# A change to a kernel

A Trainium2 kernel in raw Bass for eight cores. Each change is traced through the code before it is run; then its result is given, and at the end why.

## The inputs

From the reference program:

~~~python
kernel_name = 'mk_cond_seq_d1_seqx_r2_7b0f0c'
~~~

The reference program's inputs, by name, type and shape, before any split over the cores:

~~~text
x: float32 [2, 2048, 512]
cond_1024: float32 [2, 512]
L0_cond_ln1_w: float32 [512]
L0_cond_ln1_b: float32 [512]
L0_cond_ln2_w: float32 [512]
L0_cond_ln2_b: float32 [512]
L0_cond_ada_w: float32 [512, 3072]
L0_cond_ada_b: float32 [3072]
L0_cond_qkv_w: float32 [512, 1536]
L0_cond_qkv_b: float32 [1536]
L0_cond_proj_w: float32 [512, 512]
L0_cond_proj_b: float32 [512]
L0_cond_fc1_w: float32 [512, 2048]
L0_cond_fc1_b: float32 [2048]
L0_cond_fc2_w: float32 [2048, 512]
L0_cond_fc2_b: float32 [512]
~~~

## The kernel

This version passes the check below. Parts that the changes do not touch are left out, as marked.

~~~python
from contextlib import ExitStack
import numpy as np
import concourse.bass as bass
from concourse import mybir
F32 = mybir.dt.float32
F32R = mybir.dt.float32r
ALU = mybir.AluOpType
ACT = mybir.ActivationFunctionType
AX_X = mybir.AxisListType.X
NCORES = 8
P = 128
B, L, D = 2, 2048, 512
H, HD = 16, 32
FF = 4 * D
LN_EPS = 1e-5
KT = D // P
FT = FF // P
PER_ROW = NCORES // B
CH = L // PER_ROW
NCH = L // CH
TT = CH // P
HG = P // HD
NG = H // HG
NKT = L // P
SCALE = 1.0 / float(np.sqrt(np.float32(HD)))
NADA = 6
STACK = 3 * HD
C_COND, C_LN1W, C_LN1B, C_LN2W, C_LN2B = 0, 4, 8, 12, 16
C_ADAB = 20
C_QKVB = C_ADAB + NADA * KT
C_FC1B = C_QKVB + 3 * KT
N_COLS = C_FC1B + FT
OUT = []
# ... lines 34 to 42 left out
U = {item: u for u, item in enumerate(OUT)}
FIRST = [U[("k", c, 0)] for c in range(NCH)] + [len(OUT)]
KQ = [item for item in OUT if item[0] in "kq"]
NBANK = 3
NST = 3
# ... lines 48 to 52 left out
RING = 4
LAG = 2
PAIRS, QUADS = NKT // 2, NKT // 4
LAST = NG - 1
EARLY = 4
def split_terms(a_hi, a_lo, b_hi, b_lo):
    return ((a_hi, b_hi), (a_hi, b_lo), (a_lo, b_hi))
# ... lines 60 to 64 left out
def maxima_in_phase1(u):
    counts = [n for chunk in MX_INSIDE for n in chunk]
    at = sum(counts[:u])
# ... lines 68 to 97 left out
def build(nc, ins, out):
    with ExitStack() as ctx:
        def sb(name, shape, dt=F32):
            return ctx.enter_context(nc.sbuf_tensor(name, shape, dt))
        def sem(name):
            return ctx.enter_context(nc.semaphore(name))
        k_dram = nc.dram_tensor("k_dram", [NG, 2, P, L], F32)
        q_dram = nc.dram_tensor("q_dram", [NG, 2, P, CH], F32)
        rec_dram = nc.dram_tensor("rec_dram", [HG, CH], F32)
        ident = sb("ident", [P, P])
        pick4 = sb("pick4", [P, P])
        ones = sb("ones", [P, HD])
        minus_half = sb("minus_half", [P, 1])
        scrap = sb("scrap", [P, 2])
        cols = sb("cols", [P, N_COLS])
        expc, den, rden, silu = sb("expc", [P, KT]), sb("den", [P, KT]), sb("rden", [P, KT]), sb("silu", [P, KT])
        silu_rep = sb("silu_rep", [P, KT, HD])
# ... lines 115 to 120 stand in the diff
        mrow = sb("mrow", [MXQ, P], F32R)
        den_flat, rec_flat = sb("den_flat", [P, HG * CH // P]), sb("rec_flat", [P, HG * CH // P])
        gates = sb("gates", [P, 2, D])
        W = [P, KT, D]
        full = [STACK + 1, HG, L]
        r = overlay(nc, ctx, "stack_a", [("ks0", full, F32R)],
                    [("wp_raw", W, F32), ("wp_hi", W, F32R), ("a_hi", W, F32R), ("xres", [P, TT, D], F32)],
                    [("wp_lo", W, F32R), ("wp_hi_", W, F32R), ("bp_bc", [P, D], F32)],
# ... lines 129 to 149 stand in the diff
                     + [("aT", [P, NG, CH], F32), ("rec", [P, CH], F32)],
                     [(f"w1_raw{n}", W, F32) for n in (1, 2, 3)] + [("h2_hi", W, F32R)]
                     + [(f"w1_hi{n}", W, F32R) for n in (1, 2, 3)] + [("h2_lo", W, F32R)] + [("a_lo", [P, NG, CH], F32R)],
                     [(f"w1_lo{n}", W, F32R) for n in (1, 2, 3)])
        ks, vs, qs = [r["ks0"], r["ks1"]], r["vs"], [r[f"qs{n}"] for n in range(3)]
        w_raw = [r[f"w{n}_raw"] for n in "kqv"]
        w_hi = [r[f"w{n}_hi"] for n in "kqv"]
# ... lines 157 to 163 stand in the diff
        wp_raw, wp_hi, wp_lo, xres, bp_bc, b2_bc = r["wp_raw"], r["wp_hi"], r["wp_lo"], r["xres"], r["bp_bc"], rec
        w1_raw, w1_hi, w1_lo = ([r[f"w1_{h}{n}"] for n in range(4)] for h in ("raw", "hi", "lo"))
        w2_raw, w2_hi, w2_lo = ([r[f"w2_{h}{n}"] for n in range(4)] for h in ("raw", "hi", "lo"))
# ... lines 167 to 169 left out
        bank = [ctx.enter_context(nc.psum_tensor(f"bank{n}", [P, CH], F32)) for n in range(8)]
        mx_ps, ring_ps = bank[0:3], bank[3:6]
        tr_ps = [b[:, :].rearrange("p (k t) -> p k t", k=KT) for b in bank[6:8]]
        tr_first = tr_ps + [b[:, :].rearrange("p (k t) -> p k t", k=KT) for b in (mx_ps[2], ring_ps[2])]
# ... lines 174 to 179 left out
        w_loaded = [None] + [sem(f"w_loaded{n}") for n in (1, 2)]
        wk_loaded = [sem(f"wk_loaded{n}") for n in range(2)]
        x_loaded = [sem(f"x_loaded{n}") for n in range(2)]
        k_stored = [sem(f"k_stored{n}") for n in range(NG)]
        q_stored = [sem(f"q_stored{n}") for n in range(NG)]
        k_loaded = [[sem(f"k_loaded{g}_{n}") for n in range(NCH)] for g in range(NG)]
        q_loaded = [sem(f"q_loaded{n}") for n in range(NG)]
        ones_copied = sem("ones_copied")
        m_loaded = [sem(f"m_loaded{n}") for n in range(NG)]
        tail_loaded, wp_loaded, b2_loaded = sem("tail_loaded"), sem("wp_loaded"), sem("b2_loaded")
        w1_loaded = [sem(f"w1_loaded{n}") for n in range(4)]
        w2_loaded = [sem(f"w2_loaded{n}") for n in range(4)]
        out_stored = sem("out_stored")
        zeroed, pick_zeroed, consts_set, ident_done, ones_set = sem("zeroed"), sem("pick_zeroed"), sem("consts_set"), sem("ident_done"), sem("ones_set")
# ... lines 194 to 203 stand in the diff
        s_full, exp_done, values_done, sums_done = sem("s_full"), sem("exp_done"), sem("values_done"), sem("sums_done")
        pool_pairs = sem("pool_pairs")
        o_copied, den_copied, rec_done, norm_done = sem("o_copied"), sem("den_copied"), sem("rec_done"), sem("norm_done")
        den_spread, rec_stored, rec_loaded, den_turned, rec_spread, rec_turned = sem("den_spread"), sem("rec_stored"), sem("rec_loaded"), sem("den_turned"), sem("rec_spread"), sem("rec_turned")
        wp_gated, wp_hi_done, wp_lo_done, res_biased = sem("wp_gated"), sem("wp_hi_done"), sem("wp_lo_done"), sem("res_biased")
        w1_hi_done, w1_lo_done = sem("w1_hi_done"), sem("w1_lo_done")
        w2_gated, w2_hi_done, w2_lo_done = sem("w2_gated"), sem("w2_hi_done"), sem("w2_lo_done")
        a_hi_done, a_hi_tiles, a_lo_done = sem("a_hi_done"), sem("a_hi_tiles"), sem("a_lo_done")
        proj_full, x1_done, xm_done, xm_turned, h32m_done = sem("proj_full"), sem("x1_done"), sem("xm_done"), sem("xm_turned"), sem("h32m_done")
        h2_hi_done, h2_done, f_full, g32_done, g_hi_done, g_done = (sem(n) for n in ("h2_hi_done", "h2_done", "f_full", "g32_done", "g_hi_done", "g_done"))
# ... lines 214 to 216 left out
        def stored(n):
            kind, c, g = KQ[n]
# ... lines 219 to 226 left out
        def turn_bank(n):
            return tr_first[n] if n < TT else tr_ps[n % 2]
# ... lines 229 to 242 left out
        def _(sp):
# ... lines 244 to 247 left out
            def load_ada(n):
                sp.dma_start(ada[n][:, :, :], ins["ada_w"][n].rearrange("(k p) n -> p k n", p=P)).then_inc(ada_loaded[n], 16)
            def load_wk(n):
                half = slice(2 * n, 2 * n + 2)
                sp.dma_start(w_raw[0][:, half, :], ins["qkv_w"].rearrange("(k p) n -> p k n", p=P)[:, half, D:2 * D]).then_inc(wk_loaded[n], 16)
            def stage_out(n, u):
                kind, c, g = KQ[n]
                sp.wait_ge(*freed(u))
                dst = k_dram[g, :, :, c * CH:(c + 1) * CH] if kind == "k" else q_dram[g, :, :, :]
# ... lines 257 to 267 left out
            def store_max(s):
                sp.wait_ge(mx_free, turn_use(s) + 1)
                sp.dma_start(qs[s % 3][STACK:STACK + 1, :, :].bitcast(F32).rearrange("o j (q p) -> o (j q) p", p=P),
                             mrow[:, :].bitcast(F32)).then_inc(m_loaded[s], 16)
            def invert(s):
                sp.wait_ge(den_copied, s + 1)
                sp.dma_start(den_flat[:, :], rec[0:P:HD, :].rearrange("j (r q) -> j r q", r=HD)).then_inc(den_spread, 16)
                sp.wait_ge(rec_done, s + 1)
                sp.dma_start(rec_dram[:, :].rearrange("j (r q) -> (j r) q", r=HD), rec_flat[:, :]).then_inc(rec_stored, 16)
                sp.wait_ge(rec_stored, 16 * (s + 1))
# ... lines 278 to 288 stand in the diff
            for n, piece in enumerate((2, 5)):
# ... lines 290 to 295 stand in the diff
                if kind in "kq":
                    stage_out(KQ.index((kind, c, i)), u)
                if late:
                    late()
                    late = None
                if kind == "k" and i == 0:
# ... lines 302 to 307 left out
                if c + 2 < NCH and tile_at(pos) in (4, 8):
                    load_x(2 * (c + 2) + tile_at(pos) // 8)
                if c == 0 and pos == 9:
                    sp.wait_ge(out_full, U[("q", 0, NG - 1)] + 1)
                    load_ada(2)
                    load_ada(3)
                if c == 1 and pos in (8, 11):
                    n = 4 + (pos == 11)
                    sp.wait_ge(out_full, U[("part", 1, n - 2)] + 1)
                    load_ada(n)
# ... lines 318 to 324 stand in the diff
                if s >= 1:
                    invert(s - 1)
                for c in range(NCH):
                    if c == NCH - 1:
                        store_max(s + 1)
                    sp.wait_ge(s_full, HG * (NKT * s + TT * (c + 1)))
# ... lines 331 to 349 left out
            for n in range(1, 4):
                load_w1(n)
                load_w2(n)
                if n == 1:
                    sp.wait_ge(norm_done, LAST + TT)
                    sp.dma_start(b2_bc[:, :], ins["fc2_b"][None, :].to_broadcast([P, D])).then_inc(b2_loaded, 16)
            for k in range(TT):
                sp.wait_ge(out_done, k + 1)
                sp.dma_start(out_v[:, k, :], xres[:, k, :]).then_inc(out_stored, 16)
            sp.wait_ge(out_stored, 16 * TT)
        @block.gpsimd
        def _(pool):
            nc.gpsimd.memset(ident[:, :], 0.0).then_inc(zeroed, 1)
            nc.gpsimd.memset(minus_half[:, :], -0.5).then_inc(consts_set, 1)
            pool.wait_ge(zeroed, 1)
# ... lines 365 to 383 stand in the diff
                    if paired(s, p):
                        for j in range(HG):
                            add_pair(pool, s, p, j)
            for k in range(TT):
# ... lines 388 to 398 stand in the diff
                last.then_inc(sem_, 1)
# ... lines 400 to 406 stand in the diff
            def maximum(s, k):
                c, j, q = k // MXQ, k // TT % HG, k % TT
                if k == 0:
                    pe.wait_ge(q_loaded[s], 48)
                if j == 0 and q == 0:
                    pe.wait_ge(k_loaded[s][c], 48)
                n = max_use(s, k)
                if n >= NBANK:
                    pe.wait_ge(mx_free, n - NBANK + 1)
                nc.tensor.matmul(mx_ps[n % NBANK][:, :], qs[s % 3][0:STACK, j, q * P:(q + 1) * P],
                                 ks[s % 2][0:STACK, j, c * CH:(c + 1) * CH], start=True, stop=True).then_inc(mx_full, 1)
            def turn_max(s):
                n = turn_use(s)
                pe.wait_ge(m16_done, s + 1)
                pe.wait_ge(mx_free, n - NBANK + 1)
                nc.tensor.transpose(mx_ps[n % NBANK][0:MXQ, 0:P], m16[:, :], ident[:, :]).then_inc(mx_full, 1)
            def output(u):
                kind, c, i = OUT[u]
                dst = ring_ps[u % NBANK]
                if u >= NBANK:
                    pe.wait_ge(*freed(u - NBANK))
                if kind == "part":
# ... lines 429 to 437 left out
                else:
# ... lines 439 to 446 left out
                    for k in range(KT):
                        h_hi, h_lo = hT_hi[c % 2][:, k, :], hT_lo[c % 2][:, k, :]
                        if kind == "v":
                            tok = slice(i * P, (i + 1) * P)
# ... lines 451 to 454 left out
                        for lhs, rhs in terms:
                            last = nc.tensor.matmul(dst[:, :], lhs, rhs, start=(n == 0), stop=(n == 3 * KT - 1))
                            n += 1
                            if n == 3 * KT:
                                last.then_inc(out_full, 1)
                            if n == first:
                                turn_max(0)
                            while given < len(inner) * (n - first) // (3 * KT - first):
                                maximum(*inner[given])
                                given += 1
# ... lines 465 to 499 stand in the diff
                    transposes(TT * (c + 1) + at // 2)
            def score(s, kt, j):
                n = HG * (NKT * s + kt) + j
                m = n - HG * NKT * LAST
                if m >= 2 * NBANK:
                    pe.wait_ge(exp_done, n - 2 * NBANK + 1)
                elif m >= NBANK:
                    pe.wait_ge(mx_free, turn_use(LAST) + 1)
                elif n < NBANK:
# ... lines 509 to 515 left out
            def values(s, kt):
# ... lines 517 to 519 left out
                for j in range(HG):
                    f = slice(s * P + j * HD, s * P + (j + 1) * HD)
                    last = nc.tensor.matmul(o_ps[j * HD:(j + 1) * HD, :], vs[:, kt, f], prob[kt % RING][:, j, :],
                                            start=(kt == 0), stop=(kt == NKT - 1))
                last.then_inc(values_done, 1)
            def key_sums(s, p, ends):
# ... lines 526 to 528 left out
                for j in range(HG):
                    last = nc.tensor.matmul(den_ps[j * HD:(j + 1) * HD, :], ones[:, :], pair[pair_slot(s, p)][:, j, :],
# ... lines 531 to 533 left out
            def direct_sums(kt):
                if kt == FIRST_DIRECT:
                    pe.wait_ge(den_copied, LAST)
                for j in range(HG):
                    last = nc.tensor.matmul(den_ps[j * HD:(j + 1) * HD, :], ones[:, :], prob[kt % RING][:, j, :],
# ... lines 539 to 546 left out
            def narrow(s, kt):
# ... lines 548 to 555 left out
                for p in range(PAIRS):
# ... lines 557 to 560 left out
                    if s == LAST and p in LAST_PAIRS and LAST_PAIR_AT[p] == kt:
                        key_sums(s, p, False)
            def proj(k, g):
                tok = slice(k * P, (k + 1) * P)
                for n, (lhs, rhs) in enumerate(split_terms(a_hi[:, g, tok], a_lo[:, g, tok], wp_hi[:, g, :], wp_lo[:, g, :])):
                    last = nc.tensor.matmul(proj_ps[k][:, :], lhs, rhs, start=(g == 0 and n == 0), stop=(g == LAST and n == 2))
                return last
            for s in range(NG):
                pe.wait_ge(m_loaded[s], 16)
                if s == 1:
                    pe.wait_ge(ones_copied, 16)
                if s == 0:
                    pe.wait_ge(ones_set, 1)
                    pe.wait_ge(consts_set, 2)
                for kt in range(NKT):
                    todo = maxima_in_step(s, kt)
                    turning = s + 1 < NG and kt == TURN_AT
                    for j in range(HG):
                        part_j = todo[len(todo) * j // HG:len(todo) * (j + 1) // HG] if not turning else todo if j == HG - 1 else []
# ... lines 580 to 591 left out
            def turn_den():
                pe.wait_ge(den_copied, NG)
                for q in range(TT):
                    last = nc.tensor.transpose(den_turn[:, q, :], rec[:, q * P:(q + 1) * P], ident[:, :])
                last.then_inc(den_turned, 1)
            def turn_rec():
                pe.wait_ge(rec_spread, 1)
                for q in range(TT):
                    last = nc.tensor.transpose(rec_ps[:, q * P:(q + 1) * P], rec[:, q * P:(q + 1) * P], ident[:, :])
# ... lines 601 to 604 left out
            def turn_m(k):
# ... lines 606 to 610 left out
                for j in range(KT):
                    last = nc.tensor.transpose(tr_ps[k % 2][:, j, :], xm[k % 2][:, j * P:(j + 1) * P], ident[:, :])
# ... lines 613 to 616 left out
            def fc1(f, half=None):
                if half is None:
# ... lines 619 to 621 left out
                    tok = slice(0, CH)
                else:
                    tok = slice(half * CH // 2, (half + 1) * CH // 2)
                n, at = f // 4, slice(f % 4 * P, (f % 4 + 1) * P)
                for k in range(KT):
                    for m, (lhs, rhs) in enumerate(split_terms(w1_hi[n][:, k, at], w1_lo[n][:, k, at], h2_hi[:, k, tok], h2_lo[:, k, tok])):
                        last = nc.tensor.matmul(f_bank(f)[:, tok], lhs, rhs, start=(k == 0 and m == 0), stop=(k == KT - 1 and m == 2))
                if half != 0:
                    last.then_inc(f_full, 1)
            def fc2(f):
# ... lines 632 to 637 left out
                for k in range(TT):
                    tok = slice(k * P, (k + 1) * P)
                    for m, (lhs, rhs) in enumerate(split_terms(g_hi[f % 3][:, tok], g_lo[f % 3][:, tok], w2_hi[f // 4][:, f % 4, :], w2_lo[f // 4][:, f % 4, :])):
                        last = nc.tensor.matmul(acc_ps[k][:, :], lhs, rhs, start=(f == 0 and m == 0), stop=(f == FT - 1 and m == 2))
# ... lines 642 to 681 left out
            pe.wait_ge(h2_done, TT)
# ... lines 683 to 686 left out
                fc2(f - EARLY)
            for f in range(FT - EARLY, FT):
# ... lines 689 to 722 stand in the diff
                    n = KQ.index((kind, c, i))
# ... lines 724 to 731 stand in the diff
                elif kind == "part":
                    act.wait_ge(out_full, u + 1)
                    nc.scalar.activation(part[:, i % 2, :], src[:, :], ACT.Copy).then_inc(out_free[u % NBANK], 1)
# ... lines 735 to 741 stand in the diff
                if n >= RING:
                    act.wait_ge(values_done, n - RING + 1)
                    if paired((n - RING) // NKT, (n - RING) % NKT // 2):
                        act.wait_ge(*pair_added((n - RING) // NKT, (n - RING) % NKT // 2, j))
                nc.scalar.activation(prob[kt % RING][:, j, :], score_bank(HG * n + j)[:, :], ACT.Exp, scale=SCALE).then_inc(exp_done, 1)
            def copy_outputs(s):
                act.wait_ge(values_done, NKT * (s + 1))
                nc.scalar.activation(aT[:, s, :], o_ps[:, :], ACT.Copy).then_inc(o_copied, 1)
# ... lines 750 to 759 left out
            for s in range(NG):
                for kt in range(NKT):
# ... lines 762 to 766 left out
                            copy_denominators(s - 1)
            copy_outputs(LAST)
# ... lines 769 to 776 stand in the diff
                    act.wait_ge(values_done, NKT * NG)
                nc.scalar.activation(w2_hi[n][:, :, :], w2_raw[n][:, :, :], ACT.Copy).then_inc(w2_hi_done, 1)
            def upper_m(k):
# ... lines 780 to 782 left out
                for j in range(KT):
                    last = nc.scalar.activation(h32m[k % 2][:, j, :], tr_ps[k % 2][:, j, :], ACT.Identity,
                                                bias=mod_b[:, 1, j:j + 1], scale=mod_w[:, 1, j:j + 1])
# ... lines 786 to 796 left out
            for f in range(FT):
# ... lines 798 to 800 left out
                nc.scalar.activation(g32[f % 2][:, :], f_bank(f)[:, :], ACT.Gelu_apprx_tanh,
                                     bias=cols[:, C_FC1B + f:C_FC1B + f + 1]).then_inc(g32_done, 1)
# ... lines 803 to 807 left out
        def _(dve):
            def tile_stats(n, x, slot):
# ... lines 810 to 814 left out
                nc.vector.tensor_scalar(var_eps[:, slot:slot + 1], mv[:, slot, 1:2], LN_EPS, None, ALU.add).then_inc(eps_done, 1)
            def x_stats(n):
                dve.wait_ge(x_loaded[n // 2 % 2], 16 * (n // 4 + 1))
                tile_stats(n, x_in[n // 2 % 2][:, n % 2, :], n % TT)
            def normalise(n):
                dve.wait_ge(rstd_done, n + 1)
                if n >= 2:
                    dve.wait_ge(turned, n - 1)
# ... lines 823 to 847 stand in the diff
                dve.wait_ge(mx_full, n + 1)
                nc.vector.tensor_reduce(mpart[:, jq, c:c + 1], mx_ps[n % NBANK][:, :], AX_X, ALU.max).then_inc(mx_free, 1)
# ... lines 850 to 860 left out
            for k in range(KT):
                nc.vector.memset(pick4[k * HD:k * HD + 1, :], 1.0).then_inc(pick_done, 1)
            dve.wait_ge(cols_loaded, 16)
            dve.wait_ge(expc_done, 1)
            nc.vector.tensor_scalar(den[:, :], expc[:, :], 1.0, None, ALU.add).then_inc(den_done, 1)
            dve.wait_ge(den_done, 1)
            nc.vector.reciprocal(rden[:, :], den[:, :]).then_inc(rden_done, 1)
            dve.wait_ge(rden_done, 1)
            nc.vector.tensor_tensor(silu[:, :], cols[:, C_COND:C_COND + KT], rden[:, :], ALU.mult).then_inc(silu_done, 1)
# ... lines 870 to 895 stand in the diff
                nxt = TT * (c + 1) + at // 2
                with_tile = c + 1 < NCH and at % 2 == 0
                if with_tile and 0 <= at < 8:
                    x_stats(nxt)
# ... lines 900 to 902 left out
                    maximum(*m)
                if (0, MX - 1) in maxima_in_phase1(u):
# ... lines 905 to 913 stand in the diff
                    if i in (2, 5):
                        dve.wait_ge(bc_loaded, 32)
                        nc.vector.tensor_tensor(gates[:, i // 3, :], src[:, :], gates[:, i // 3, :], ALU.add).then_inc(out_free[b], 1)
                    else:
# ... lines 918 to 930 stand in the diff
            def late_work():
                def gate_wp():
                    dve.wait_ge(wp_loaded, 16)
                    nc.vector.tensor_tensor(wp_raw[:, :, :], wp_raw[:, :, :], gates[:, 0:1, :].to_broadcast([P, KT, D]), ALU.mult).then_inc(wp_gated, 1)
                def gate_bias():
                    dve.wait_ge(tail_loaded, 32)
                    nc.vector.tensor_tensor(bp_bc[:, :], bp_bc[:, :], gates[:, 0, :], ALU.mult).then_inc(res_biased, 1)
# ... lines 938 to 943 left out
                def wp_lower():
                    dve.wait_ge(wp_hi_done, 1)
                    nc.vector.tensor_tensor(wp_lo[:, :, :], wp_raw[:, :, :], wp_hi[:, :, :].bitcast(F32), ALU.subtract).then_inc(wp_lo_done, 1)
                def w1_upper():
                    dve.wait_ge(w1_loaded[0], 16)
                    nc.vector.tensor_copy(w1_hi[0][:, :, :], w1_raw[0][:, :, :]).then_inc(w1_hi_done, 1)
                def w1_lower():
# ... lines 951 to 962 stand in the diff
            late = late_work()
            for s in range(NG):
                for kt in range(NKT):
# ... lines 966 to 970 left out
                    if s >= 1:
                        if kt == RECIP_AT:
                            reciprocals(s - 1)
                        if kt == NORM_AT:
                            dve.wait_ge(rec_loaded, 16 * s)
                            dve.wait_ge(o_copied, s)
                            nc.vector.tensor_tensor(aT[:, s - 1, :], aT[:, s - 1, :], rec[:, :], ALU.mult).then_inc(norm_done, 1)
                    if s == LAST:
                        for work in late.get(kt, ()):
                            work()
            def normalise_a(k):
# ... lines 982 to 990 stand in the diff
                dve.wait_ge(res_biased, 2)
                nc.vector.tensor_tensor(xres[:, k, :], proj_ps[k][:, :], xres[:, k, :], ALU.add).then_inc(x1_done, 1)
                dve.wait_ge(x1_done, k + 1)
                tile_stats(NKT + k, xres[:, k, :], k)
            def normalise_m(k):
                dve.wait_ge(rstd_done, NKT + k + 1)
                if k >= 2:
                    dve.wait_ge(xm_turned, k - 1)
                nc.vector.tensor_scalar(xm[k % 2][:, :], xres[:, k, :], mv[:, k, 0:1], rstd[:, k:k + 1], ALU.subtract, ALU.mult).then_inc(xm_done, 1)
            def split_m(k):
                tok = slice(k * P, (k + 1) * P)
# ... lines 1002 to 1079 left out
def kernel(x, cond_1024, **layer):
# ... lines 1081 to 1087 left out
    for core in range(NCORES):
        b, at = core // PER_ROW, core % PER_ROW * CH
# ... lines 1090 to 1100 left out
~~~

## The check

Each version is built for the chip and then run in the instruction-level simulator with its race detector on. The run must end, and the outputs must be finite and agree with the reference within bounds. A version can fail by a data race, a semaphore race, a deadlock, NaN or inf, wrong values, a read of memory that it has not written, or a refusal by the build. The simulator fills memory that was never written with NaN and refuses most reads of bytes that still belong to an earlier tile.

## Change 1, to the kernel above

~~~diff
--- before.py
+++ after.py
@@ -115,6 +115,7 @@
         mod = sb("mod", [P, 4, KT])
         mod_t = sb("mod_t", [P, 2, KT])
         mod_w, mod_b = sb("mod_w", [P, 2, KT]), sb("mod_b", [P, 2, KT])
+        mod_b_rep, qkv_b = sb("mod_b_rep", [P, KT, HD]), sb("qkv_b", [P, 3 * KT])
         stats, mv = sb("stats", [P, TT, 6]), sb("mv", [P, TT, 2])
         var_eps, rstd = sb("var_eps", [P, TT]), sb("rstd", [P, TT])
         mpart, m16 = sb("mpart", [P, MXQ, NCH]), sb("m16", [P, MXQ])
@@ -129,21 +130,20 @@
                     [(f"g_hi{n}", [P, CH], F32R) for n in range(3)] + [(f"g_lo{n}", [P, CH], F32R) for n in range(3)]
                     + [(f"g32_{n}", [P, CH], F32) for n in range(2)])
         r |= overlay(nc, ctx, "stack_b", [("ks1", full, F32R)],
-                     [("wk_raw", W, F32), ("wk_hi", W, F32R), ("wq_raw", W, F32), ("wq_hi", W, F32R)],
-                     [("wk_lo", W, F32R), ("wk_hi_", W, F32R), ("wq_lo", W, F32R)],
+                     [("wk_lo", W, F32R), ("wk_hi", W, F32R), ("wq_raw", W, F32), ("wq_hi", W, F32R)],
+                     [("wk_sp2", [P, 2, KT, D], F32), ("wq_lo", W, F32R)],
                      [("wk_sp", [P, 2, KT, D], F32), ("ada2", W, F32), ("ada3", W, F32)],
                      [(f"w2_raw{n}", W, F32) for n in range(4)], [(f"w2_lo{n}", W, F32R) for n in range(4)])
         r |= overlay(nc, ctx, "values", [("vs", [P, NKT, D], F32)], [(f"w2_hi{n}", W, F32R) for n in range(4)])
         r |= overlay(nc, ctx, "query_stacks", [(f"qs{n}", [STACK + 1, HG, CH], F32R) for n in range(3)],
                      [("xm0", [P, D], F32), ("xm1", [P, D], F32), ("h32m0", W[:2] + [P], F32), ("h32m1", W[:2] + [P], F32),
                       ("w1_raw0", W, F32), ("w1_hi0", W, F32R)],
-                     [("qs0_sp", W, F32), ("w1_lo0", W, F32R)])
-        tile = [P, KT, P]
+                     [("qs0_sp", W, F32), ("w1_lo0", W, F32R)], [("qs01_sp", [P, 2, KT, D], F32), ("wk_raw", W, F32)])
         r |= overlay(nc, ctx, "work",
                      [("wv_raw", W, F32), ("wv_hi", W, F32R)]
                      + [(f"hT_{h}{n}", W, F32R) for n in range(2) for h in ("hi", "lo")]
                      + [(f"x_in{n}", [P, 2, D], F32) for n in range(2)] + [(f"xn{n}", [P, D], F32) for n in range(2)]
-                     + [(f"h32_{n}", tile, F32) for n in range(2)] + [(f"st{n}", [P, 2, CH], F32R) for n in range(NST)]
+                     + [(f"st{n}", [P, 2, CH], F32R) for n in range(NST)]
                      + [("part", [P, 2, D], F32)],
                      [("wv_lo", W, F32R), ("wv_sp", W, F32), ("hT_sp", W, F32), ("hT_sp2", W, F32), ("ada0", W, F32), ("ada1", W, F32)],
                      [(f"prob{n}", [P, HG, CH], F32) for n in range(RING)] + [(f"pair{n}", [P, HG, CH], F32) for n in range(4)]
@@ -157,7 +157,7 @@
         w_lo = [r[f"w{n}_lo"] for n in "kqv"]
         ada = [r["ada0"], r["ada1"], r["ada2"], r["ada3"], r["ada2"], r["ada3"]]
         hT_hi, hT_lo = [r["hT_hi0"], r["hT_hi1"]], [r["hT_lo0"], r["hT_lo1"]]
-        x_in, xn, h32 = [r["x_in0"], r["x_in1"]], [r["xn0"], r["xn1"]], [r["h32_0"], r["h32_1"]]
+        x_in, xn = [r["x_in0"], r["x_in1"]], [r["xn0"], r["xn1"]]
         st, part = [r[f"st{n}"] for n in range(NST)], r["part"]
         prob, pair = [r[f"prob{n}"] for n in range(RING)], [r[f"pair{n}"] for n in range(4)]
         aT, a_hi, a_lo, rec = r["aT"], r["a_hi"], r["a_lo"], r["rec"]
@@ -194,10 +194,10 @@
         expc_done, den_done, rden_done, silu_done, rep_done, pick_done = (sem(f"{n}_done") for n in ("expc", "den", "rden", "silu", "rep", "pick"))
         part_full, part_done, col_full, col_done = sem("part_full"), sem("part_done"), sem("col_full"), sem("col_done")
         mod_tmp, mod_done = sem("mod_tmp"), sem("mod_done")
-        wk_hi_done = [sem(f"wk_hi_done{n}") for n in range(2)]
-        wk_lo_done, w_hi_done, w_lo_done = (sem(n) for n in ("wk_lo_done", "w_hi_done", "w_lo_done"))
+        wk_hi_done, wk_lo_done, w_hi_done, w_lo_done = (sem(n) for n in ("wk_hi_done", "wk_lo_done", "w_hi_done", "w_lo_done"))
+        b_rep_done, qkv_b_done = sem("b_rep_done"), sem("qkv_b_done")
         stats_done, mv_done, eps_done, rstd_done = sem("stats_done"), sem("mv_done"), sem("eps_done"), sem("rstd_done")
-        xn_done, turned, h32_done, hT_hi_done, hT_done = sem("xn_done"), sem("turned"), sem("h32_done"), sem("hT_hi_done"), sem("hT_done")
+        xn_done, turned, hT_hi_done, hT_done = sem("xn_done"), sem("turned"), sem("hT_hi_done"), sem("hT_done")
         out_full, hi_done = sem("out_full"), sem("hi_done")
         out_free = [sem(f"out_free{n}") for n in range(NBANK)]
         mx_full, mx_free, m16_done = sem("mx_full"), sem("mx_free"), sem("m16_done")
@@ -278,11 +278,11 @@
                 sp.dma_start(rec[:, :], rec_dram[:, None, :].to_broadcast([HG, HD, CH])).then_inc(rec_loaded, 16)
             sp.dma_start(cols[:, :], ins["cols"]).then_inc(cols_loaded, 16)
             load_x(0)
-            load_ada(0)
             load_ada(1)
             load_wk(0)
+            load_wk(1)
             load_x(1)
-            load_wk(1)
+            load_ada(0)
             for n in (1, 2):
                 at = (n - 1) * 2 * D
                 sp.dma_start(w_raw[n][:, :, :], ins["qkv_w"].rearrange("(k p) n -> p k n", p=P)[:, :, at:at + D]).then_inc(w_loaded[n], 16)
@@ -290,6 +290,9 @@
                 sp.dma_start(gates[:, n, :], ins["ada_b"][None, piece * D:(piece + 1) * D].to_broadcast([P, D])).then_inc(bc_loaded, 16)
             load_x(2)
             load_x(3)
+            sp.wait_ge(consts_set, 2)
+            for n in range(2):
+                sp.dma_start(ks[0][STACK:STACK + 1, 2 * n:2 * n + 2, :].bitcast(F32).rearrange("o j (q p) -> o (j q) p", p=HD), ones[:, :]).then_inc(ones_set, 16)
             late = None
             for u, (kind, c, i) in enumerate(OUT):
                 pos = u - FIRST[c]
@@ -318,7 +321,7 @@
             sp.wait_ge(out_full, U[("k", NCH - 1, NG - 1)] + 1)
             for c in range(NCH):
                 load_k(1, c)
-            sp.wait_ge(ones_set, 1)
+            sp.wait_ge(ones_set, 32)
             sp.dma_start(ks[1][STACK:STACK + 1, :, :].bitcast(F32), ks[0][STACK:STACK + 1, :, :].bitcast(F32)).then_inc(ones_copied, 16)
             store_max(0)
             for s in range(2):
@@ -365,19 +368,11 @@
             nc.gpsimd.affine_select(out=ident[:, :], in_=ident[:, :], compare_op=ALU.not_equal, fill=1.0, base=0,
                                     pattern=[[-1, P]], channel_multiplier=1).then_inc(ident_done, 1)
             nc.gpsimd.memset(ones[:, :], 1.0).then_inc(consts_set, 1)
-            pool.wait_ge(consts_set, 2)
-            nc.gpsimd.memset(ks[0][STACK:STACK + 1, :, :].bitcast(F32), 1.0).then_inc(ones_set, 1)
-            pool.wait_ge(ones_set, 1)
             def rstds(n, slot):
                 pool.wait_ge(eps_done, n + 1)
                 nc.gpsimd.tensor_tensor(rstd[:, slot:slot + 1], var_eps[:, slot:slot + 1], minus_half[:, :], ALU.pow).then_inc(rstd_done, 1)
             pool.wait_ge(consts_set, 1)
-            for k in (0, 2):
-                rstds(k, k)
-                rstds(k + 1, k + 1)
-                pool.wait_ge(wk_hi_done[k // 2], 1)
-                nc.gpsimd.tensor_tensor(w_lo[0][:, k:k + 2, :], w_raw[0][:, k:k + 2, :], w_hi[0][:, k:k + 2, :].bitcast(F32), ALU.subtract).then_inc(wk_lo_done, 1)
-            for n in range(TT, NKT):
+            for n in range(NKT):
                 rstds(n, n % TT)
             for s in range(NG):
                 for p in range(PAIRS):
@@ -388,11 +383,13 @@
                 rstds(NKT + k, k)
         @block.tensor
         def _(pe):
+            def row_parts(dst, vec, mat, sem_):
+                for k in range(KT):
+                    last = nc.tensor.matmul(dst[k * HD:(k + 1) * HD, :], vec[:, k, :], mat[:, k, :], start=True, stop=True)
+                last.then_inc(sem_, 1)
             def partials(dst, n, sem_):
                 pe.wait_ge(ada_loaded[n], 16)
-                for k in range(KT):
-                    last = nc.tensor.matmul(dst[k * HD:(k + 1) * HD, :], silu_rep[:, k, :], ada[n][:, k, :], start=True, stop=True)
-                last.then_inc(sem_, 1)
+                row_parts(dst, silu_rep, ada[n], sem_)
             def columns(dst, n, sem_):
                 for m in range(KT):
                     last = nc.tensor.matmul(dst[:, m:m + 1], part[:, n % 2, m * P:(m + 1) * P], pick4[:, 0:1], start=True, stop=True)
@@ -400,7 +397,7 @@
             def transposes(n):
                 pe.wait_ge(xn_done, n + 1)
                 if n >= TT:
-                    pe.wait_ge(h32_done, n - 1)
+                    pe.wait_ge(hT_done, n - 1)
                 for j in range(KT):
                     last = nc.tensor.transpose(turn_bank(n)[:, j, :], xn[n % 2][:, j * P:(j + 1) * P], ident[:, :])
                 last.then_inc(turned, 1)
@@ -465,35 +462,60 @@
                     return
                 for m in maxima_in_phase1(u):
                     maximum(*m)
+            def early_ada(at, n):
+                if at >= 1:
+                    pe.wait_ge(part_done, at)
+                partials(mx_ps[0], n, part_full)
+            def early_bias(at, n):
+                pe.wait_ge(part_done, at)
+                pe.wait_ge(b_rep_done, 1)
+                if n >= 1:
+                    pe.wait_ge(w_loaded[n], 16)
+                row_parts(mx_ps[0], mod_b_rep, w_raw[n], part_full)
+            def early_columns(at):
+                pe.wait_ge(part_done, at + 1)
+                if at >= 1:
+                    pe.wait_ge(col_done, at)
+                columns(mx_ps[1], at, col_full)
             pe.wait_ge(ident_done, 1)
             transposes(0)
             transposes(1)
             pe.wait_ge(rep_done, KT)
-            for n in range(2):
-                partials(mx_ps[n], n, part_full)
-            for n in range(2):
-                pe.wait_ge(part_done, n + 1)
-                pe.wait_ge(pick_done, KT)
-                columns(ring_ps[n], n, col_full)
-            def first_outputs(u, half):
-                pe.wait_ge(hT_done, 2 * half + 2)
+            early_ada(0, 1)
+            pe.wait_ge(pick_done, KT)
+            early_columns(0)
+            def first_terms(u, half, k):
                 tok, f = slice(half * CH // 2, (half + 1) * CH // 2), slice(u * P, (u + 1) * P)
-                for k in range(KT):
-                    if half == 0 and u == 0 and k % 2 == 0:
-                        pe.wait_ge(wk_lo_done, k // 2 + 1)
-                    for n, (lhs, rhs) in enumerate(split_terms(w_hi[0][:, k, f], w_lo[0][:, k, f], hT_hi[0][:, k, tok], hT_lo[0][:, k, tok])):
-                        last = nc.tensor.matmul(ring_ps[u][:, tok], lhs, rhs, start=(k == 0 and n == 0), stop=(k == KT - 1 and n == 2))
-                if half == 1:
-                    last.then_inc(out_full, 1)
+                for n, (lhs, rhs) in enumerate(split_terms(w_hi[0][:, k, f], w_lo[0][:, k, f], hT_hi[0][:, k, tok], hT_lo[0][:, k, tok])):
+                    last = nc.tensor.matmul(ring_ps[u][:, tok], lhs, rhs, start=(k == 0 and n == 0), stop=(k == KT - 1 and n == 2))
+                return last
+            pe.wait_ge(hT_done, 2)
+            for k in range(KT):
+                pe.wait_ge(wk_lo_done, k + 1)
+                for u in range(2):
+                    first_terms(u, 0, k)
+            early_ada(1, 0)
             transposes(2)
             transposes(3)
-            first_outputs(0, 0)
-            first_outputs(1, 0)
+            early_columns(1)
+            pe.wait_ge(hT_done, TT)
             for u in range(2):
-                first_outputs(u, 1)
+                for k in range(KT):
+                    last = first_terms(u, 1, k)
+                last.then_inc(out_full, 1)
+                if u == 0:
+                    early_bias(2, 0)
+            early_columns(2)
+            early_bias(3, 1)
             for u, (kind, c, i) in enumerate(OUT):
                 if u >= 2:
                     output(u)
+                if u == 2:
+                    early_columns(3)
+                if u == 3:
+                    early_bias(4, 2)
+                if u == 4:
+                    early_columns(4)
                 pos = u - FIRST[c]
                 at = tile_at(pos)
                 if c + 1 < NCH and at in (1, 3, 5, 7):
@@ -689,34 +711,38 @@
                 fc2(f)
         @block.scalar
         def _(act):
-            def modulate(n):
-                act.wait_ge(mod_done, 2)
+            def upper_h(n):
+                c, tok = n // TT, slice(n % TT * P, (n % TT + 1) * P)
                 act.wait_ge(turned, n + 1)
-                if n >= 2:
-                    act.wait_ge(hT_done, n - 1)
-                for j in range(KT):
-                    last = nc.scalar.activation(h32[n % 2][:, j, :], turn_bank(n)[:, j, :], ACT.Identity,
-                                                bias=mod_b[:, 0, j:j + 1], scale=mod_w[:, 0, j:j + 1])
-                last.then_inc(h32_done, 1)
+                if n % TT == 0 and c >= 1:
+                    act.wait_ge(out_full, max(FIRST[c - 1], 1))
+                nc.scalar.activation(hT_hi[c % 2][:, :, tok], turn_bank(n)[:, :, :], ACT.Copy).then_inc(hT_hi_done, 1)
+            def copy_part(at):
+                act.wait_ge(part_full, at + 1)
+                if at >= 2:
+                    act.wait_ge(col_full, at - 1)
+                nc.scalar.activation(part[:, at % 2, :], mx_ps[0][:, :], ACT.Copy).then_inc(part_done, 1)
             act.wait_ge(cols_loaded, 16)
             nc.scalar.activation(expc[:, :], cols[:, C_COND:C_COND + KT], ACT.Exp, scale=-1.0).then_inc(expc_done, 1)
-            for n in range(2):
-                act.wait_ge(part_full, n + 1)
-                nc.scalar.activation(part[:, n, :], mx_ps[n][:, :], ACT.Copy).then_inc(part_done, 1)
             def upper(n):
                 act.wait_ge(w_loaded[n], 16)
-                nc.scalar.activation(w_hi[n][:, :, :], w_raw[n][:, :, :], ACT.Copy).then_inc(w_hi_done, 1)
-            def upper_k(n):
-                act.wait_ge(wk_loaded[n], 16)
-                nc.scalar.activation(w_hi[0][:, 2 * n:2 * n + 2, :], w_raw[0][:, 2 * n:2 * n + 2, :], ACT.Copy).then_inc(wk_hi_done[n], 1)
-            upper_k(0)
-            modulate(0)
-            modulate(1)
-            upper_k(1)
-            modulate(2)
-            modulate(3)
+                act.wait_ge(mod_done, 1)
+                for k in range(KT):
+                    nc.scalar.activation(w_hi[n][:, k, :], w_raw[n][:, k, :], ACT.Identity, scale=mod_w[:, 0, k:k + 1]).then_inc(w_hi_done, 1)
+            def upper_k():
+                act.wait_ge(mod_done, 1)
+                for k in range(KT):
+                    act.wait_ge(wk_loaded[k // 2], 16)
+                    nc.scalar.activation(w_hi[0][:, k, :], w_raw[0][:, k, :], ACT.Identity, scale=mod_w[:, 0, k:k + 1]).then_inc(wk_hi_done, 1)
+            upper_h(0)
+            upper_h(1)
+            copy_part(0)
+            upper_k()
+            copy_part(1)
+            upper_h(2)
+            upper_h(3)
             upper(1)
-            upper(2)
+            copy_part(2)
             for u, (kind, c, i) in enumerate(OUT):
                 src = ring_ps[u % NBANK]
                 if kind in "kq":
@@ -724,8 +750,9 @@
                     act.wait_ge(out_full, u + 1)
                     if n >= NST:
                         act.wait_ge(*stored(n - NST))
-                    at = C_QKVB + (KT if kind == "k" else 0) + i
-                    nc.scalar.activation(st[n % NST][:, 0, :], src[:, :], ACT.Identity, bias=cols[:, at:at + 1]).then_inc(hi_done, 1)
+                    act.wait_ge(qkv_b_done, 1 if kind == "k" else 2)
+                    at = (KT if kind == "k" else 0) + i
+                    nc.scalar.activation(st[n % NST][:, 0, :], src[:, :], ACT.Identity, bias=qkv_b[:, at:at + 1]).then_inc(hi_done, 1)
                 elif kind == "v":
                     act.wait_ge(out_full, u + 1)
                     nc.scalar.activation(vs[:, TT * c + i, :], src[:, :], ACT.Copy).then_inc(out_free[u % NBANK], 1)
@@ -735,7 +762,13 @@
                 pos = u - FIRST[c]
                 at = tile_at(pos)
                 if c + 1 < NCH and at in (1, 3, 5, 7):
-                    modulate(TT * (c + 1) + at // 2)
+                    upper_h(TT * (c + 1) + at // 2)
+                if u == 1:
+                    copy_part(3)
+                if u == 2:
+                    upper(2)
+                if u == 3:
+                    copy_part(4)
             def exponential(s, kt, j):
                 n = NKT * s + kt
                 act.wait_ge(s_full, HG * n + j + 1)
@@ -769,8 +802,9 @@
             copy_denominators(LAST)
             def upper_a(k):
                 act.wait_ge(norm_done, LAST + k + 1)
-                tok, at = slice(k * P, (k + 1) * P), C_QKVB + 2 * KT + LAST
-                nc.scalar.activation(a_hi[:, LAST, tok], aT[:, LAST, tok], ACT.Identity, bias=cols[:, at:at + 1]).then_inc(a_hi_tiles, 1)
+                act.wait_ge(qkv_b_done, 3)
+                tok, at = slice(k * P, (k + 1) * P), 2 * KT + LAST
+                nc.scalar.activation(a_hi[:, LAST, tok], aT[:, LAST, tok], ACT.Identity, bias=qkv_b[:, at:at + 1]).then_inc(a_hi_tiles, 1)
             def upper2(n):
                 act.wait_ge(w2_gated, n + 1)
                 if n == 0:
@@ -823,25 +857,30 @@
                 slot = n % TT
                 nc.vector.tensor_scalar(xn[n % 2][:, :], x_in[n // 2 % 2][:, n % 2, :], mv[:, slot, 0:1], rstd[:, slot:slot + 1],
                                         ALU.subtract, ALU.mult).then_inc(xn_done, 1)
-            def split_h(n):
+            def lower_h(n):
                 c, tok = n // TT, slice(n % TT * P, (n % TT + 1) * P)
-                dve.wait_ge(h32_done, n + 1)
-                if n % TT == 0 and c >= 1:
-                    dve.wait_ge(out_full, max(FIRST[max(c - 1, 0)], 1))
-                nc.vector.tensor_copy(hT_hi[c % 2][:, :, tok], h32[n % 2][:, :, :]).then_inc(hT_hi_done, 1)
                 dve.wait_ge(hT_hi_done, n + 1)
-                nc.vector.tensor_tensor(hT_lo[c % 2][:, :, tok], h32[n % 2][:, :, :], hT_hi[c % 2][:, :, tok].bitcast(F32),
+                nc.vector.tensor_tensor(hT_lo[c % 2][:, :, tok], turn_bank(n)[:, :, :], hT_hi[c % 2][:, :, tok].bitcast(F32),
                                         ALU.subtract).then_inc(hT_done, 1)
             def lower(n):
-                dve.wait_ge(w_hi_done, n)
-                nc.vector.tensor_tensor(w_lo[n][:, :, :], w_raw[n][:, :, :], w_hi[n][:, :, :].bitcast(F32), ALU.subtract).then_inc(w_lo_done, 1)
-            def modulation(n):
-                lw, lb = ((C_LN1W, C_LN1B), (C_LN2W, C_LN2B))[n]
-                scale, shift = mod[:, 2 * n + 1, :], mod[:, 2 * n, :]
-                nc.vector.scalar_tensor_tensor(mod_w[:, n, :], scale, 1.0, cols[:, lw:lw + KT], ALU.add, ALU.mult).then_inc(mod_done, 1)
-                nc.vector.scalar_tensor_tensor(mod_t[:, n, :], scale, 1.0, cols[:, lb:lb + KT], ALU.add, ALU.mult).then_inc(mod_tmp, 1)
+                dve.wait_ge(part_full, n + 3)
+                for k in range(KT):
+                    dve.wait_ge(w_hi_done, KT * (n - 1) + k + 1)
+                    last = nc.vector.scalar_tensor_tensor(w_lo[n][:, k, :], w_raw[n][:, k, :], mod_w[:, 0, k:k + 1], w_hi[n][:, k, :].bitcast(F32),
+                                                          ALU.mult, ALU.subtract)
+                last.then_inc(w_lo_done, 1)
+            def lower_k(k):
+                dve.wait_ge(wk_hi_done, k + 1)
+                nc.vector.scalar_tensor_tensor(w_lo[0][:, k, :], w_raw[0][:, k, :], mod_w[:, 0, k:k + 1], w_hi[0][:, k, :].bitcast(F32),
+                                               ALU.mult, ALU.subtract).then_inc(wk_lo_done, 1)
+            def modulation_scale(n):
+                lw = (C_LN1W, C_LN2W)[n]
+                nc.vector.scalar_tensor_tensor(mod_w[:, n, :], mod[:, 2 * n + 1, :], 1.0, cols[:, lw:lw + KT], ALU.add, ALU.mult).then_inc(mod_done, 1)
+            def modulation_shift(n):
+                lb = (C_LN1B, C_LN2B)[n]
+                nc.vector.scalar_tensor_tensor(mod_t[:, n, :], mod[:, 2 * n + 1, :], 1.0, cols[:, lb:lb + KT], ALU.add, ALU.mult).then_inc(mod_tmp, 1)
                 dve.wait_ge(mod_tmp, n + 1)
-                nc.vector.tensor_tensor(mod_b[:, n, :], mod_t[:, n, :], shift, ALU.add).then_inc(mod_done, 1)
+                nc.vector.tensor_tensor(mod_b[:, n, :], mod_t[:, n, :], mod[:, 2 * n, :], ALU.add).then_inc(mod_done, 1)
             def maximum(s, k):
                 n = max_use(s, k)
                 c, jq = k // MXQ, k % MXQ
@@ -870,26 +909,37 @@
             dve.wait_ge(silu_done, 1)
             for k in range(KT):
                 nc.vector.tensor_copy(silu_rep[:, k, :], silu[:, k:k + 1].to_broadcast([P, HD])).then_inc(rep_done, 1)
-            def modulation_column(n):
-                dve.wait_ge(col_full, n + 1)
-                nc.vector.tensor_tensor(mod[:, n, :], ring_ps[n][:, 0:KT], cols[:, C_ADAB + n * KT:C_ADAB + (n + 1) * KT], ALU.add).then_inc(col_done, 1)
-                if n == 1:
-                    dve.wait_ge(col_done, 2)
-                    modulation(0)
+            def modulation_column(at, n):
+                dve.wait_ge(col_full, at + 1)
+                nc.vector.tensor_tensor(mod[:, n, :], mx_ps[1][:, 0:KT], cols[:, C_ADAB + n * KT:C_ADAB + (n + 1) * KT], ALU.add).then_inc(col_done, 1)
+                dve.wait_ge(col_done, at + 1)
+            def bias_column(at, n):
+                dve.wait_ge(col_full, at + 1)
+                nc.vector.tensor_tensor(qkv_b[:, n * KT:(n + 1) * KT], mx_ps[1][:, 0:KT], cols[:, C_QKVB + n * KT:C_QKVB + (n + 1) * KT], ALU.add).then_inc(qkv_b_done, 1)
             x_stats(0)
             x_stats(1)
             normalise(0)
             normalise(1)
-            modulation_column(0)
-            modulation_column(1)
+            lower_h(0)
+            lower_h(1)
+            modulation_column(0, 1)
+            modulation_scale(0)
+            dve.wait_ge(mod_done, 1)
+            lower_k(0)
+            lower_k(1)
             x_stats(2)
+            lower_k(2)
             x_stats(3)
+            lower_k(3)
             normalise(2)
-            split_h(0)
             normalise(3)
-            split_h(1)
-            split_h(2)
-            split_h(3)
+            lower_h(2)
+            lower_h(3)
+            modulation_column(1, 0)
+            modulation_shift(0)
+            dve.wait_ge(mod_done, 2)
+            nc.vector.tensor_copy(mod_b_rep[:, :, :], mod_b[:, 0, :].rearrange("p (k o) -> p k o", o=1).to_broadcast([P, KT, HD])).then_inc(b_rep_done, 1)
+            bias_column(2, 1)
             for u, (kind, c, i) in enumerate(OUT):
                 pos, src, b = u - FIRST[c], ring_ps[u % NBANK], u % NBANK
                 at = tile_at(pos)
@@ -905,9 +955,9 @@
                     combine(0)
                 if kind in "kq":
                     n = KQ.index((kind, c, i))
-                    col = C_QKVB + (KT if kind == "k" else 0) + i
+                    col = (KT if kind == "k" else 0) + i
                     dve.wait_ge(hi_done, n + 1)
-                    nc.vector.scalar_tensor_tensor(st[n % NST][:, 1, :], src[:, :], cols[:, col:col + 1], st[n % NST][:, 0, :].bitcast(F32),
+                    nc.vector.scalar_tensor_tensor(st[n % NST][:, 1, :], src[:, :], qkv_b[:, col:col + 1], st[n % NST][:, 0, :].bitcast(F32),
                                                    ALU.add, ALU.subtract).then_inc(out_free[b], 1)
                 elif kind == "sum":
                     dve.wait_ge(out_full, u + 1)
@@ -918,13 +968,16 @@
                         nc.vector.tensor_tensor(mod[:, i - 1, :], src[:, 0:KT], cols[:, C_ADAB + i * KT:C_ADAB + (i + 1) * KT], ALU.add).then_inc(out_free[b], 1)
                     if i == 4:
                         dve.wait_ge(*freed(u))
-                        modulation(1)
+                        modulation_scale(1)
+                        modulation_shift(1)
                 if with_tile and 0 <= at < 8:
                     normalise(nxt)
                 if with_tile and at in (2, 4, 6, 8):
-                    split_h(nxt - 1)
+                    lower_h(nxt - 1)
                 if c == 0 and pos in (1, 4):
                     lower(1 + pos // 4)
+                if c == 0 and pos in (2, 5):
+                    bias_column(3 + pos // 4, 2 * (pos // 4))
             def reciprocals(s):
                 dve.wait_ge(den_spread, 16 * (s + 1))
                 nc.vector.reciprocal(rec_flat[:, :], den_flat[:, :]).then_inc(rec_done, 1)
@@ -951,12 +1004,13 @@
                     dve.wait_ge(w1_hi_done, 1)
                     nc.vector.tensor_tensor(w1_lo[0][:, :, :], w1_raw[0][:, :, :], w1_hi[0][:, :, :].bitcast(F32), ALU.subtract).then_inc(w1_lo_done, 1)
                 def split_a(g):
-                    at = C_QKVB + 2 * KT + g
+                    at = 2 * KT + g
                     dve.wait_ge(norm_done, g + 1)
                     dve.wait_ge(res_biased, 2)
-                    nc.vector.tensor_scalar(a_hi[:, g, :], aT[:, g, :], cols[:, at:at + 1], None, ALU.add).then_inc(a_hi_done, 1)
+                    dve.wait_ge(qkv_b_done, 3)
+                    nc.vector.tensor_scalar(a_hi[:, g, :], aT[:, g, :], qkv_b[:, at:at + 1], None, ALU.add).then_inc(a_hi_done, 1)
                     dve.wait_ge(a_hi_done, g + 1)
-                    nc.vector.scalar_tensor_tensor(a_lo[:, g, :], aT[:, g, :], cols[:, at:at + 1], a_hi[:, g, :].bitcast(F32),
+                    nc.vector.scalar_tensor_tensor(a_lo[:, g, :], aT[:, g, :], qkv_b[:, at:at + 1], a_hi[:, g, :].bitcast(F32),
                                                    ALU.add, ALU.subtract).then_inc(a_lo_done, 1)
                 return {4: [gate_wp, wp_upper, wp_lower], 5: [gate_bias, add_bias], 6: [w1_upper], 9: [w1_lower, lambda: split_a(0)],
                         14: [lambda: split_a(1)], 15: [lambda: split_a(2)]}
@@ -982,9 +1036,9 @@
                 tok = slice(k * P, (k + 1) * P)
                 nc.vector.tensor_tensor(aT[:, LAST, tok], aT[:, LAST, tok], rec_ps[:, tok], ALU.mult).then_inc(norm_done, 1)
             def lower_a(k):
-                tok, at = slice(k * P, (k + 1) * P), C_QKVB + 2 * KT + LAST
+                tok, at = slice(k * P, (k + 1) * P), 2 * KT + LAST
                 dve.wait_ge(a_hi_tiles, k + 1)
-                nc.vector.scalar_tensor_tensor(a_lo[:, LAST, tok], aT[:, LAST, tok], cols[:, at:at + 1], a_hi[:, LAST, tok].bitcast(F32),
+                nc.vector.scalar_tensor_tensor(a_lo[:, LAST, tok], aT[:, LAST, tok], qkv_b[:, at:at + 1], a_hi[:, LAST, tok].bitcast(F32),
                                                ALU.add, ALU.subtract).then_inc(a_lo_done, 1)
             def residual(k):
                 dve.wait_ge(proj_full, k + 1)
~~~

### Trace

1. The diff, in order.
 - Buffers: adds `mod_b_rep` [P,KT,HD] and `qkv_b` [P,12]. The overlays move `wk_raw` to query_stacks behind 2·W and put `wk_lo` in its place in stack_b. `h32_*` go.
 - Semaphores: `wk_hi_done` becomes one semaphore, `b_rep_done` and `qkv_b_done` are new, `h32_done` goes.
 - SP: loads reordered; two DMAs write row 96 of `ks[0]` from `ones`, each +16 on `ones_set`; the later wait is 32.
 - Pool: the ones-row memset and the wk lower subtraction go.
 - PE: `row_parts`; `transposes` waits `hT_done`; `early_ada`, `early_bias` and `early_columns` use mx_ps[0] and mx_ps[1]; `first_terms` uses ring_ps[0..1].
 - ACT: `upper_h`, `copy_part`, scaled `upper` and `upper_k`, bias from `qkv_b`.
 - DVE: `lower_h`, `lower_k`, scaled `lower`, `modulation_column(at, n)`, `bias_column`, split modulation, `qkv_b` in the stack and a-split operands.

2. Overlay moves. `wk_raw` sits at offset 2·W in query_stacks, after `qs01_sp`. With CH = 512, HG = 4 and F32R, each qs is 8 KiB per partition and so is W, so `wk_raw` lies on qs2. Does a qs2 write come before the last read of `wk_raw`? Slot s % 3 = 2 belongs to s = 2, which reaches the row-96 `store_max(2)` only in the attention phase, after every k output. The loads of qs2 itself are in lines left out. In stack_b, `wk_lo` is at 0, `wk_hi` at W, `wk_sp2` spans 2·W, `wq_lo` starts at 2·W. The columns of an overlay are separate lists, and the second list starts after whatever spacing `overlay` applies; its body is left out, so nothing is concluded from it.

3. The ones row. `ks[0][96:97, 2n:2n+2, :]` is 1×2×2048, rearranged with p = 32 to 1×128×32. `ones` is 128×32, so the element counts are equal, and n = 0, 1 cover all four j. `sp.wait_ge(consts_set, 2)` covers both memsets. The PE line `pe.wait_ge(ones_set, 1)` is unchanged: can it pass with only one DMA landed? Before it stands `pe.wait_ge(m_loaded[s], 16)`, and `store_max(0)` is issued after `sp.wait_ge(ones_set, 32)`. Both DMAs are therefore complete first. The Trainium skill's page on DMA says only the full count means all data landed, and 32 is the full count of two. That closes it.

4. Arithmetic. The new form is (w∘W)ᵀx̂ + Wᵀb + bias. `w_raw` order is k, q, v, while the bias columns are q, k, v. `early_bias(2, 0)` is k and pairs with `bias_column(2, 1)`. `early_bias(3, 1)` is q and pairs at pos 2 with `bias_column(3, 0)`. `early_bias(4, 2)` is v and pairs at pos 5 with `bias_column(4, 2)`. The indices agree.

5. Start of PE.
 - `transposes(0)` and `transposes(1)` go to tr_ps[0] and tr_ps[1].
 - `early_ada(0, 1)` brings `part_full` to 1.
 - ACT runs `upper_h(0)`, `upper_h(1)`, then `copy_part(0)`, giving `part_done` 1.
 - `early_columns(0)` waits `part_done` 1 and gives `col_full` 1.
 - DVE does `lower_h(0)`, `lower_h(1)`, then `modulation_column(0, 1)`, which ends `.then_inc(col_done, 1)`: `col_done` = 1. `modulation_scale(0)` gives `mod_done` 1.
 - ACT `upper_k` and DVE `lower_k(0..3)` take `wk_lo_done` to 4. The intervening `x_stats(2)` and `x_stats(3)` need x loads and nothing from PE.
 - No cycle here.

6. Middle of the prologue.
 - PE finishes half 0 of both outputs, then `early_ada(1, 0)` waits `part_done` 1 and gives `part_full` 2.
 - ACT `copy_part(1)` gives `part_done` 2.
 - `transposes(2)` and `transposes(3)` use mx_ps[2] and ring_ps[2].
 - `early_columns(1)` waits `part_done` 2 and `col_done` 1, giving `col_full` 2.
 - DVE `lower_h(2)` and `lower_h(3)` give `hT_done` 4. `modulation_column(1, 0)` gives `col_done` 2. `modulation_shift(0)` and the copy give `mod_done` 2 and `b_rep_done` 1.
 - Half 1 has start=True in the same bank as finished half 0. The Trainium skill's PSUM page says this clears bits and not data, and half 0 is complete, so its sums stand.
 - output(2) later writes ring_ps[2], which tile 3 used; `pe.wait_ge(hT_done, TT)` is ahead of it.

7. Bias for k. After u == 0, `early_bias(2, 0)` waits `part_done` 2 and `b_rep_done` 1: `part_full` = 3. ACT `upper(1)`, then `copy_part(2)` with `col_full` ≥ 1: `part_done` = 3. `early_columns(2)` waits `part_done` 3 and `col_done` 2, both met: `col_full` = 3. DVE `bias_column(2, 1)` waits `col_full` 3 and ends `.then_inc(qkv_b_done, 1)`. `qkv_b_done` = 1, and `col_done` stays at 2.

8. Bias for q. `early_bias(3, 1)` waits `part_done` 3 and w_loaded[1]: `part_full` = 4. ACT reaches `copy_part(3)` at u == 1; it waits `col_full` ≥ 2, so `part_done` = 4. PE issues output(2), then `if u == 2: early_columns(3)`. Its lines are `pe.wait_ge(part_done, at + 1)`, which is 4 and is met, and `pe.wait_ge(col_done, at)`, which is `col_done` ≥ 3. Who raises `col_done` to 3? `modulation_column` is called only as (0, 1) and (1, 0), two increments. `bias_column` increments only `qkv_b_done`. The loop's `sum` branch writes `mod[:, i - 1, :]` with `.then_inc(out_free[b], 1)`. `modulation_scale` and `modulation_shift` touch `mod_done` and `mod_tmp`. No printed line supplies a third increment. In the code before the change, `col_done` reached exactly 2 through the same helper, awaited by `dve.wait_ge(col_done, 2)`. A hidden increment there could have let that wait pass early, so none is indicated.

9. Consequence. PE stops on `col_done` ≥ 3 with the value 2. DVE stops at pos 2 in `bias_column(3, 0)`, which waits `col_full` 4, and only the blocked columns call gives that. Outputs from u = 3 on never appear on PE, ACT waits for them, and SP waits for `out_full`. Even a DVE that ran ahead could not help, because `bias_column` never increments `col_done`. The stop depends on no timing.

10. Remaining places, briefly. `lower(1)` waits `part_full` 4 and `lower(2)` waits 5; `early_bias(4, 2)` would supply 5 at u == 3, after the blocked point. `lower(1)` itself gets its 4 before the block. ACT's `qkv_b_done` 2 for q also comes only after the blocked point. The OUT order is left out, but output(2) is the last before the blocked call whatever its kind.

11. Weighing. The ones row, the bank reuse of ring_ps[2] and the bias indexing close. `early_columns(3)` asks for a third `col_done` that nothing printed gives, and this is met on every schedule before any output is stored. The forecast is a deadlock at PE's u == 2, with DVE waiting on `col_full` 4. The layout of `overlay` remains unseen and could matter only as a build or data fault, for which no sign is printed.

Verdict before the run: it deadlocks (chance of passing: 3 in 100).

### Result

The version deadlocked.

~~~text
DeadlockException: Deadlock detected!
simulate(): machine quiescent with 39 timeline(s) still parked — deadlock:
  core 0 I-289: parked on SemWait { wait: SyncWait { sync_type: semaphore, id: 184, ant_name: Some("eps_done"), wait_mode: sem_ge_imm, wait_value: Some(6), wait_reg: None }, receive_overhead_ns: 35 }
  core 0 I-3452: parked on SemWait { wait: SyncWait { sync_type: semaphore, id: 187, ant_name: Some("turned"), wait_mode: sem_ge_imm, wait_value: Some(5), wait_reg: None }, receive_overhead_ns: 4 }
  core 0 I-4809: parked on SemWait { wait: SyncWait { sync_type: semaphore, id: 172, ant_name: Some("col_full"), wait_mode: sem_ge_imm, wait_value: Some(4), wait_reg: None }, receive_overhead_ns: 7 }
[cut]
~~~

## Trying a fix

Step 8 found this fault: `early_columns(3)` asks for `col_done` 3, which only ever reaches 2. DVE's `col_full` 4, ACT's `turned` 5 and Pool's `eps_done` 6 are the waits left behind it; the message is cut before PE's. PE must wait for `qkv_b_done`, the semaphore of the bias columns' reader.

~~~diff
--- before.py
+++ after.py
@@ -475,5 +475,7 @@
             def early_columns(at):
                 pe.wait_ge(part_done, at + 1)
-                if at >= 1:
+                if at >= 3:
+                    pe.wait_ge(qkv_b_done, at - 2)
+                elif at >= 1:
                     pe.wait_ge(col_done, at)
                 columns(mx_ps[1], at, col_full)
@@ -593,5 +595,5 @@
                     pe.wait_ge(ones_copied, 16)
                 if s == 0:
-                    pe.wait_ge(ones_set, 1)
+                    pe.wait_ge(ones_set, 32)
                     pe.wait_ge(consts_set, 2)
                 for kt in range(NKT):
~~~

Columns 3 and 4 now wait for `qkv_b_done` 1 and 2, which `bias_column(2, 1)` and `bias_column(3, 0)` give before PE needs them, so `mx_ps[1]` is still protected. Raising the PE wait on `ones_set` to 32 counts both row DMAs and cannot block, since SP awaits the same count. The remaining risk is the first maximum in `mx_ps[1]` against the last bias read, whose place in OUT is left out, and the unseen overlay. Chance of passing: 84 in 100.

The patched version passed the check.

The pass confirms that no wait is left unmet and that the checker reports no race in this run (not run on a chip). The first hunk cures the deadlock; it gives up nothing of the change. The `ones_set` hunk adds order already implied through `m_loaded`, and no run tested it alone. The forecast's "give before PE needs them" is not shown: PE may wait. No wait in `maximum` itself orders it at n == 1 after `bias_column(4, 2)`.

## Why change 1 failed

The deciding rule comes from the code: a wait for at least a count can pass only if that many increments are issued, and a reused bank is guarded by the semaphore which its last reader raises, or by one whose increment is ordered after that read. Before the change each `columns` call of the prologue had a bank of its own, `ring_ps[n]`, so no reuse wait stood between them, and `col_done` needed its two increments only. A chip would hang as well; the Trainium skill's page on debugging hangs names unsatisfiable semaphore waits as a cause (not run).

The trace in hindsight. Step 8 decided it, and steps 5 to 8 recount correctly. Step 9 holds for DVE. Its words on the missing outputs, "ACT waits for them", are false: ACT is parked on `turned`, for tile 4. Its "SP waits for `out_full`" is not shown: for a k or q item the printed wait in `stage_out` is `sp.wait_ge(*freed(u))`. Step 11's "before any output is stored" holds for the kernel's final outputs only; nothing in PE's stop keeps SP from staging the first k output, which DVE frees before its pos 2.

The trace never asked what orders `maximum` at n == 1, which overwrites `mx_ps[1]`, after `bias_column(4, 2)`. The forecast of the try named it, and the patched version passed without a wait added for it. In this run the two were therefore likely ordered through other waits, placed by left-out lines; a wait of `maximum` at n == 1 for `qkv_b_done` 3 would state the order outright.

Step 3 closed the `ones_set` 1 wait through `m_loaded` and 32. The patched version asks for 32; whether the checker would have objected to 1 is not run. Step 2 left `overlay` open and step 10 the order of OUT; the pass shows no fault from either.

To carry over. When a shared scratch bank gets further users through a new helper, total the increments of the semaphore that guards its reuse, and check that each later wait, including that of the bank's next owner, is for a semaphore that the previous reader really raises or for one raised only after that read.
